# A change to a kernel

A Trainium2 kernel in Tile for eight cores. Each change is traced through the code before it is run; then its result is given, and at the end why.

## The inputs

From the reference program:

~~~python
kernel_name = 'mk_conv_preact_d2_conv_nchw64_r2_238195'
~~~

The reference program's inputs, by name, type and shape, before any split over the cores:

~~~text
x: bfloat16 [4, 32, 128, 128]
L0_conv_W_in: bfloat16 [255, 32]
L0_conv_W_dw: bfloat16 [85, 1, 3, 3]
L0_conv_fft_weight: bfloat16 [85, 1, 1, 8, 5]
L0_conv_W_out: bfloat16 [32, 85]
L1_conv_W_in: bfloat16 [255, 32]
L1_conv_W_dw: bfloat16 [85, 1, 3, 3]
L1_conv_fft_weight: bfloat16 [85, 1, 1, 8, 5]
L1_conv_W_out: bfloat16 [32, 85]
~~~

## The kernel

This version passes the check below. Lines that stand in the diff are not repeated here, as marked.

~~~python
import numpy as np
# ... lines 2 to 18 stand in the diff
    rows, widx = [], []
    hh, ww = np.meshgrid(np.arange(8), np.arange(8), indexing="ij")
    for v in range(5):
        for u in range(8):
            if v in (0, 4):
                if u > 4:
                    continue
                ids = [(u, v)] if u in (0, 4) else [(u, v), (8 - u, v)]
            else:
                ids = [(u, v)]
            ph = 2 * np.pi * (u * hh + v * ww) / 8
            c, s = np.cos(ph), np.sin(ph)
            for b in ((c,) if (v in (0, 4) and u in (0, 4)) else (c, s)):
                rows.append((b / np.linalg.norm(b)).reshape(64))
                widx.append(ids)
    F = np.array(rows)
    assert F.shape == (64, 64) and np.allclose(F @ F.T, np.eye(64))
    S = np.zeros((40, 64))
    for f, ids in enumerate(widx):
        for (u, v) in ids:
            S[u * 5 + v, f] += 1.0 / len(ids)
    return F, S
def _consts():
    F, S = _dft()
    A = np.zeros((8, 2, 8, 2, 64))
    for p in range(2):
        A[:, p, :, p, :] = F.reshape(64, 8, 8).transpose(1, 2, 0)
    A = A.reshape(128, 128)
    cb = np.zeros((128, 512))
    cb[:, 0:128] = np.eye(128)
    cb[:, 128:256] = A
    cb[:, 256:384] = A.T
# ... lines 51 to 107 stand in the diff
            wdw = pool.tile([HID, 9], BF, name=f"wdw{l}")
            nc.scalar.dma_start(out=wdw[:], in_=W_dw[:, :, :, :].rearrange("o u a b -> o (u a b)"))
            wff = pool.tile([HID, 40], BF, name=f"wff{l}")
            nc.scalar.dma_start(out=wff[:], in_=W_ff[:, :, :, :, :].rearrange("o u t a b -> o (u t a b)"))
# ... lines 112 to 117 stand in the diff
                    in0=win[:, 0, :].unsqueeze(1).broadcast_to([HID, 3, DIM]),
                    in1=wdw[:, 3 * dy:3 * dy + 3].unsqueeze(2).broadcast_to([HID, 3, DIM]), op=ALU.mult)
# ... lines 120 to 308 stand in the diff
~~~

## The check

Each version is built for the chip and then run in the instruction-level simulator with its race detector on. The run must end, and the outputs must be finite and agree with the reference within bounds. A version can fail by a data race, a semaphore race, a deadlock, NaN or inf, wrong values, a read of memory that it has not written, or a refusal by the build. The simulator fills memory that was never written with NaN and refuses most reads of bytes that still belong to an earlier tile. Tile gives a tile its slot at its first write; tiles of one tag take their slots in the order in which the code first writes them, while other ready work may be reordered; a deadlock over slots is found when the kernel is built.

## Change 1, to the kernel above

~~~diff
--- before.py
+++ after.py
@@ -2,17 +2,20 @@
 import ml_dtypes
 import concourse.bass as bass
 import concourse.tile as tile
+from contextlib import ExitStack
 from concourse import mybir
 from concourse.libnrt import get_dma_mask_from_physical, logical_to_physical_core_id, PhysicalAddress
 BF = mybir.dt.bfloat16
 F32 = mybir.dt.float32
-ACT = mybir.ActivationFunctionType
+U32 = mybir.dt.uint32
+AF = mybir.ActivationFunctionType
 ALU = mybir.AluOpType
 HID, DIM = 85, 32
 BASE = 4
 L = BASE + 66 * 128 + 4
 GN_EPS = 1e-5
-SHIFT = (-1, 0, 1, 0)
+SHIFT = (-1, 0, 1)
+ORDER = (3, 0, 1, 2)
 def input_shard_spec():
     return {"x": (("core_a", "core_b"), None, None, None)}
 def _dft():
@@ -51,57 +54,73 @@
     cb[0:40, 384:448] = S
     cb[0:40, 448:512] = S
     k = np.arange(128)
-    comb = (k[:, None] % 32 == k[None, :] % 32).astype(np.float32)
-    return cb.astype(ml_dtypes.bfloat16), comb
-def _targets(arm):
+    cf = np.zeros((128, 132), np.float32)
+    cf[:, 0:128] = k[:, None] % 32 == k[None, :] % 32
+    cf[:, 128:132] = k[:, None] // 32 == np.arange(4)[None, :]
+    msk = np.zeros((8, 128, 2), np.float32)
+    for r in range(8):
+        msk[r, :, 0] = r % 2
+        msk[r, :, 1] = 1 - r % 2
+    return cb.astype(ml_dtypes.bfloat16), cf, msk
+def _peer(arm, r):
     me = arm.logical
-    base = me - me % 8
-    rank = me % 8
-    def to(r):
-        phys = logical_to_physical_core_id(base + r, arm.node_id_4)
-        pa = PhysicalAddress.from_phys(phys, node_id=arm.node_id_4)
-        return dict(pid=pa.pnc, routing_id=pa.rid,
-                    dma_engine_mask=get_dma_mask_from_physical(arm.pa.phys, phys))
-    return rank, to
+    phys = logical_to_physical_core_id(me - me % 8 + r, arm.node_id_4)
+    pa = PhysicalAddress.from_phys(phys, node_id=arm.node_id_4)
+    return dict(pid=pa.pnc, routing_id=pa.rid, dma_engine_mask=get_dma_mask_from_physical(arm.pa.phys, phys))
+def _engines(mask):
+    return bin(mask).count("1")
 def kernel(tc, ins, outs):
     nc = tc.nc
-    cb_np, comb_np = _consts()
+    cb_np, cf_np, msk_np = _consts()
     cb_d = nc.inline_tensor(cb_np, name="cb")
-    comb_d = nc.inline_tensor(comb_np, name="comb")
-    msk_np = np.zeros((8, 128, 2), np.float32)
-    for r in range(8):
-        msk_np[r, :, 0] = r % 2
-        msk_np[r, :, 1] = 1 - r % 2
+    cf_d = nc.inline_tensor(cf_np, name="cf")
     msk_d = nc.inline_tensor(msk_np, name="msk")
     x, out = ins["x"], outs[0]
     pid = nc.sync.partition_id()
     h = pid % 2
-    from contextlib import ExitStack
+    POOL = [mybir.EngineType.Pool]
+    GROUPS = [list(range(8))]
     with ExitStack() as es:
         pool = es.enter_context(tc.sbuf_pool(name="c", bufs=1))
         work = es.enter_context(tc.sbuf_pool(name="w", bufs=2))
-        psA = es.enter_context(tc.psum_pool(name="pa", bufs=1))
-        psB = es.enter_context(tc.psum_pool(name="pb", bufs=3))
-        psC = es.enter_context(tc.psum_pool(name="pc", bufs=2))
-        psD = es.enter_context(tc.psum_pool(name="pd", bufs=1))
-        XR = [pool.tile([128, L], BF, name=f"XR{l}") for l in range(2)]
-        XN = [pool.tile([128, 8, 66 * 16], BF, name=f"XN{l}") for l in range(2)]
-        xs = [pool.tile([128, 8, 256], BF, name=f"xs{i}") for i in range(3)]
-        xo = pool.tile([128, 8, 256], BF, name="xo")
+        psG = es.enter_context(tc.psum_pool(name="pg", bufs=1))
+        psV = es.enter_context(tc.psum_pool(name="pv", bufs=3))
+        psE = es.enter_context(tc.psum_pool(name="pe", bufs=1))
+        dram = es.enter_context(tc.tile_pool(name="d", bufs=1, space=bass.MemoryType.DRAM))
+        XC = [pool.tile([128, L], BF, name=f"XC{l}") for l in range(2)]
+        HX = [pool.tile([128, 2, 136], BF, name=f"HX{l}") for l in range(2)]
+        XS = [pool.tile([128, 4, 512], BF, name=f"XS{l}") for l in range(2)]
+        XH = [pool.tile([128, 4, 4, 128], BF, name=f"XH{l}") for l in range(2)]
+        XB0 = pool.tile([128, 4, 512], BF, name="XB0")
+        XB1 = pool.tile([128, 4, 512], BF, name="XB1")
+        xo = pool.tile([128, 2048], BF, name="xo")
+        X2 = pool.tile([128, 4, 512], BF, name="X2")
+        obuf = dram.tile([4, DIM, 128, 128], BF, name="obuf")
         cb = pool.tile([128, 512], BF, name="cbs")
-        comb = pool.tile([128, 128], F32, name="combs")
+        cf = pool.tile([128, 132], F32, name="cfs")
         msk = pool.tile([128, 2], F32, name="msks")
         half = x[0, :, bass.ds(h * 64, 64), :]
         other = x[0, :, bass.ds((1 - h) * 64, 64), :]
-        for k in range(8):
-            nc.sync.dma_start(out=xs[0][:, k, :], in_=half[:, 8 * k:8 * k + 8, :].rearrange("c (j r) w -> j c (r w)", j=4))
-            nc.sync.dma_start(out=xo[:, k, :], in_=other[:, 8 * k:8 * k + 8, :].rearrange("c (j r) w -> j c (r w)", j=4))
+        for j in range(4):
+            k2, hh = j // 2, j % 2
+            nc.sync.dma_start(out=XB0[32 * j:32 * j + 32, :, :].rearrange("c k (r w) -> c (k r) w", w=64),
+                              in_=half[:, 32 * k2:32 * k2 + 32, 64 * hh:64 * hh + 64])
+        nc.sync.dma_start(out=xo[:], in_=other.rearrange("c (q r) w -> q c (r w)", q=4))
         nc.scalar.dma_start(out=cb[:], in_=cb_d[:])
-        nc.scalar.dma_start(out=comb[:], in_=comb_d[:])
+        nc.scalar.dma_start(out=cf[:], in_=cf_d[:])
         nc.sync.dma_start(out=msk[:], in_=msk_d[bass.ds(pid, 1), :, :].rearrange("o p f -> (o p) f"))
+        for l in range(2):
+            nc.gpsimd.memset(HX[l][:].bitcast(U32), 0)
+            nc.gpsimd.memset(XC[l][96:128, :].bitcast(U32), 0)
+        for g in range(3):
+            d = BASE - SHIFT[g]
+            nc.sync.dma_start(out=XC[0][32 * g:32 * g + 32, d + 128:d + 65 * 128], in_=half.rearrange("c r w -> c (r w)"))
+        for g in range(3):
+            d = BASE - SHIFT[g]
+            nc.sync.dma_start(out=HX[0][32 * g:32 * g + 32, :, d:d + 128], in_=x[0, :, 63:65, :])
         I, A, AT, E = cb[:, 0:128], cb[:, 128:256], cb[:, 256:384], cb[0:40, 384:512]
-        Wc, Wf, Wg, Wo, Wr = [], [], [], [], []
-        for l in range(2):
+        comb, bdm = cf[:, 0:128], cf[:, 128:132]
+        def weights(l):
             W_in, W_dw, W_ff, W_out = (ins[f"L{l}_conv_{n}"] for n in ("W_in", "W_dw", "fft_weight", "W_out"))
             win = pool.tile([HID, 3, DIM], BF, name=f"win{l}")
             nc.scalar.dma_start(out=win[:], in_=W_in[:, :].rearrange("(t o) c -> o t c", t=3))
@@ -112,6 +131,7 @@
             wou = pool.tile([DIM, HID], BF, name=f"wou{l}")
             nc.scalar.dma_start(out=wou[:], in_=W_out[:, :])
             stg = pool.tile([HID, 5, 128], BF, name=f"stg{l}")
+            nc.gpsimd.memset(stg[:, 0:3, 96:128], 0.0)
             for dy in range(3):
                 nc.vector.tensor_tensor(
                     out=stg[:, dy, 0:96].rearrange("o (d c) -> o d c", d=3),
@@ -120,189 +140,229 @@
             for t in range(2):
                 nc.vector.tensor_copy(out=stg[:, 3 + t, :].rearrange("o (g c) -> o g c", g=4),
                                       in_=win[:, 1 + t, :].unsqueeze(1).broadcast_to([HID, 4, DIM]))
-            wc = pool.tile([96, 3, HID], BF, name=f"wc{l}")
-            pt = psA.tile([128, 2, 512], F32, name="tf")
+            r = {}
+            r["wc"] = pool.tile([128, 3, HID], F32, name=f"wc{l}")
+            pt = psV.tile([128, 512], F32, name="cv")
             for dy in range(3):
-                nc.tensor.matmul(pt[0:96, 0, HID * dy:HID * dy + HID], stg[:, dy, 0:96], I[0:HID, 0:HID], start=True, stop=True)
-            nc.vector.tensor_copy(out=wc[:], in_=pt[0:96, 0, 0:3 * HID].rearrange("p (d o) -> p d o", d=3))
-            wfg = pool.tile([128, 2, HID], BF, name=f"wfg{l}")
+                nc.tensor.matmul(pt[:, HID * dy:HID * dy + HID], stg[:, dy, :], I[0:HID, 0:HID], start=True, stop=True)
+            nc.scalar.activation(out=r["wc"][:], in_=pt[:, 0:3 * HID].rearrange("p (d o) -> p d o", d=3), func=AF.Copy)
+            pt = psV.tile([128, 512], F32, name="cv")
             for t in range(2):
-                nc.tensor.matmul(pt[:, 1, HID * t:HID * t + HID], stg[:, 3 + t, :], I[0:HID, 0:HID], start=True, stop=True)
-            nc.vector.tensor_copy(out=wfg[:], in_=pt[:, 1, 0:2 * HID].rearrange("p (d o) -> p d o", d=2))
-            wo = pool.tile([HID, DIM], BF, name=f"wo{l}")
-            pt = psA.tile([128, 2, 512], F32, name="tf")
-            nc.tensor.matmul(pt[0:HID, 0, 0:DIM], wou[:], I[0:DIM, 0:DIM], start=True, stop=True)
-            nc.vector.tensor_copy(out=wo[:], in_=pt[0:HID, 0, 0:DIM])
-            nc.tensor.matmul(pt[0:40, 1, 0:HID], wff[:], I[0:HID, 0:HID], start=True, stop=True)
+                nc.tensor.matmul(pt[:, HID * t:HID * t + HID], stg[:, 3 + t, :], I[0:HID, 0:HID], start=True, stop=True)
+            nc.tensor.matmul(pt[0:HID, 200:200 + DIM], wou[:], I[0:DIM, 0:DIM], start=True, stop=True)
+            nc.tensor.matmul(pt[0:40, 240:240 + HID], wff[:], I[0:HID, 0:HID], start=True, stop=True)
+            r["wf"] = pool.tile([128, 4, HID], F32, name=f"wf{l}")
+            nc.vector.tensor_tensor(out=r["wf"][:], in0=pt[:, 0:HID].unsqueeze(1).broadcast_to([128, 4, HID]),
+                                    in1=bdm.unsqueeze(2).broadcast_to([128, 4, HID]), op=ALU.mult)
+            r["wg"] = pool.tile([128, HID], F32, name=f"wg{l}")
+            nc.scalar.activation(out=r["wg"][:], in_=pt[:, HID:2 * HID], func=AF.Copy)
+            r["wo"] = pool.tile([HID, DIM], BF, name=f"wo{l}")
+            nc.vector.tensor_copy(out=r["wo"][:], in_=pt[0:HID, 200:200 + DIM])
             wft = pool.tile([40, HID], BF, name=f"wft{l}")
-            nc.vector.tensor_copy(out=wft[:], in_=pt[0:40, 1, 0:HID])
-            pt = psA.tile([128, 2, 512], F32, name="tf")
-            nc.tensor.matmul(pt[:, 0, 0:HID], E, wft[:], start=True, stop=True)
-            wr = pool.tile([128, HID], F32, name=f"wr{l}")
-            nc.vector.tensor_copy(out=wr[:], in_=pt[:, 0, 0:HID])
-            Wc.append(wc); Wf.append(wfg[:, 0, :]); Wg.append(wfg[:, 1, :]); Wo.append(wo); Wr.append(wr)
-        halfexp = pool.tile([128, 1], F32, name="hexp")
-        nc.gpsimd.memset(halfexp[:], -0.5)
-        def stats_to_affine(l, sums, n):
-            ps = psD.tile([128, 256], F32, name="wo")
-            nc.tensor.matmul(ps[:, 0:2], comb[:], sums[:], start=True, stop=True)
-            return ps
-        def finish_affine(l, tot, inv_n):
-            m = pool.tile([128, 2], F32, name=f"mm{l}")
-            nc.vector.tensor_scalar(out=m[:], in0=tot, scalar1=inv_n, scalar2=None, op0=ALU.mult)
-            v = pool.tile([128, 1], F32, name=f"vv{l}")
-            nc.vector.tensor_tensor(out=v[:], in0=m[:, 0:1], in1=m[:, 0:1], op=ALU.mult)
-            nc.vector.tensor_tensor(out=v[:], in0=m[:, 1:2], in1=v[:], op=ALU.subtract)
-            nc.vector.tensor_scalar(out=v[:], in0=v[:], scalar1=0.0, scalar2=GN_EPS, op0=ALU.max, op1=ALU.add)
-            s = pool.tile([128, 1], F32, name=f"sc{l}")
-            nc.gpsimd.tensor_tensor(out=s[:], in0=v[:], in1=halfexp[:], op=ALU.pow)
-            b = pool.tile([128, 1], F32, name=f"bi{l}")
-            nc.vector.scalar_tensor_tensor(out=b[:], in0=m[:, 0:1], scalar=-1.0, in1=s[:], op0=ALU.mult, op1=ALU.mult)
-            sb = pool.tile([128, 4], F32, name=f"sb{l}")
-            for i in range(2):
-                nc.vector.tensor_tensor(out=sb[:, i:i + 1], in0=s[:], in1=msk[:, i:i + 1], op=ALU.mult)
-                nc.vector.tensor_tensor(out=sb[:, 2 + i:3 + i], in0=b[:], in1=msk[:, i:i + 1], op=ALU.mult)
-            return s, b, sb
-        def normalise(l, s, b, sb):
-            def seg(r0, r1, s_, b_):
-                sl = slice(BASE + 128 * r0, BASE + 128 * r1)
-                v = XN[l][:, :, :].rearrange("p s (r w) -> p r s w", w=16)
-                nc.vector.tensor_scalar(out=v[:, r0:r1], in0=XR[l][:, sl].rearrange("p (r s w) -> p r s w", s=8, w=16),
-                                        scalar1=s_, scalar2=b_, op0=ALU.mult, op1=ALU.add)
-                nc.gpsimd.memset(v[0:32, r0:r1, 0, 0:1], 0.0)
-                nc.gpsimd.memset(v[64:96, r0:r1, 7, 15:16], 0.0)
-            seg(0, 1, sb[:, 0:1], sb[:, 2:3])
-            for k in range(8):
-                seg(1 + 8 * k, 9 + 8 * k, s[:], b[:])
-            seg(65, 66, sb[:, 1:2], sb[:, 3:4])
+            nc.vector.tensor_copy(out=wft[:], in_=pt[0:40, 240:240 + HID])
+            pt = psV.tile([128, 512], F32, name="cv")
+            nc.tensor.matmul(pt[:, 0:HID], E, wft[:], start=True, stop=True)
+            r["wr"] = pool.tile([128, HID], F32, name=f"wr{l}")
+            nc.scalar.activation(out=r["wr"][:], in_=pt[:, 0:HID], func=AF.Copy)
+            r["dc"] = pool.tile([HID, 1], F32, name=f"dc{l}")
+            nc.vector.tensor_copy(out=r["dc"][:], in_=wff[:, 0:1])
+            return r
+        mhalf = pool.tile([128, 1], F32, name="mhalf")
+        nc.gpsimd.memset(mhalf[:], -0.5)
         def mean_ex2(st, name):
             mv = pool.tile([128, 2], F32, name="mv" + name)
             nc.vector.bn_aggr(out=mv[:], in_=st[:].rearrange("p k s -> p (k s)"))
             sums = pool.tile([128, 2], F32, name="sm" + name)
             nc.vector.tensor_copy(out=sums[:, 0:1], in_=mv[:, 0:1])
-            sq = pool.tile([128, 1], F32, name="sq" + name)
-            nc.vector.tensor_tensor(out=sq[:], in0=mv[:, 0:1], in1=mv[:, 0:1], op=ALU.mult)
-            nc.vector.tensor_tensor(out=sums[:, 1:2], in0=mv[:, 1:2], in1=sq[:], op=ALU.add)
+            nc.vector.scalar_tensor_tensor(out=sums[:, 1:2], in0=mv[:, 0:1], scalar=mv[:, 0:1], in1=mv[:, 1:2], op0=ALU.mult, op1=ALU.add)
             return sums
-        for g in range(4):
-            eng = nc.sync
-            gp = slice(32 * g, 32 * g + 32)
-            d = BASE - SHIFT[g]
-            eng.dma_start(out=XR[0][gp, d + 128:d + 65 * 128], in_=half.rearrange("c r w -> c (r w)"))
-            eng.dma_start(out=XR[0][gp, d:d + 128], in_=x[0, :, 63, :])
-            eng.dma_start(out=XR[0][gp, d + 65 * 128:d + 66 * 128], in_=x[0, :, 64, :])
-        for l in range(2):
-            for (g0, lo, hi) in ((0, BASE, BASE + 1), (64, BASE + 66 * 128 - 1, BASE + 66 * 128)):
-                nc.gpsimd.memset(XR[l][g0:g0 + 32, lo:hi], 0.0)
+        def affine(l, w, sums, inv_n):
+            ps = psE.tile([128, 512], F32, name="e1")
+            for i, s_ in enumerate(sums):
+                nc.tensor.matmul(ps[:, 0:2], comb, s_[:], start=(i == 0), stop=(i == len(sums) - 1))
+            m = pool.tile([128, 2], F32, name=f"mm{l}")
+            nc.vector.tensor_scalar(out=m[:], in0=ps[:, 0:2], scalar1=inv_n, scalar2=None, op0=ALU.mult)
+            v = pool.tile([128, 2], F32, name=f"vv{l}")
+            nc.vector.scalar_tensor_tensor(out=v[:, 0:1], in0=m[:, 0:1], scalar=m[:, 0:1], in1=m[:, 1:2], op0=ALU.mult, op1=ALU.subtract)
+            nc.vector.tensor_scalar(out=v[:, 1:2], in0=v[:, 0:1], scalar1=-1.0, scalar2=0.0, op0=ALU.mult, op1=ALU.max)
+            nc.vector.tensor_scalar(out=v[:, 1:2], in0=v[:, 1:2], scalar1=GN_EPS, scalar2=None, op0=ALU.add)
+            s = pool.tile([128, 1], F32, name=f"sc{l}")
+            nc.gpsimd.tensor_tensor(out=s[:], in0=v[:, 1:2], in1=mhalf[:], op=ALU.pow)
+            wf = pool.tile([128, 4, HID], BF, name=f"wfe{l}")
+            nc.vector.tensor_scalar(out=wf[:], in0=w["wf"][:], scalar1=s[:], scalar2=None, op0=ALU.mult)
+            wg = pool.tile([128, HID], BF, name=f"wge{l}")
+            nc.scalar.activation(out=wg[:], in_=w["wg"][:], func=AF.Copy, scale=s[:])
+            wc = pool.tile([128, 3, HID], BF, name=f"wce{l}")
+            nc.scalar.activation(out=wc[:], in_=w["wc"][:], func=AF.Copy, scale=s[:])
+            mm = pool.tile([128, 2], F32, name=f"mp{l}")
+            nc.vector.tensor_tensor(out=mm[:], in0=m[:, 0:1].broadcast_to([128, 2]), in1=msk[:], op=ALU.mult)
+            for i, slot in ((0, 0), (1, 65)):
+                nc.vector.tensor_scalar(out=XC[l][0:96, BASE + 128 * slot:BASE + 128 * slot + 128], in0=HX[l][0:96, i, BASE:BASE + 128],
+                                        scalar1=msk[0:96, i:i + 1], scalar2=mm[0:96, 1 - i:2 - i], op0=ALU.mult, op1=ALU.add)
+            xv = XC[l][:, BASE:BASE + 66 * 128].rearrange("p (r w) -> p r w", w=128)
+            for p0, c0 in ((0, 0), (64, 127)):
+                nc.vector.tensor_copy(out=xv[p0:p0 + 32, :, c0:c0 + 1], in_=m[p0:p0 + 32, 0:1].unsqueeze(1).broadcast_to([32, 66, 1]))
+            mhl = pool.tile([128, 2], BF, name=f"mhl{l}")
+            nc.vector.tensor_copy(out=mhl[:, 0:1], in_=m[:, 0:1])
+            nc.vector.tensor_tensor(out=mhl[:, 1:2], in0=m[:, 0:1], in1=mhl[:, 0:1], op=ALU.subtract)
+            pb = psE.tile([128, 512], F32, name="e1")
+            nc.tensor.matmul(pb[0:HID, 0:2], wg[0:32, :], mhl[0:32, :], start=True, stop=True)
+            nc.tensor.matmul(pb[0:HID, 2:4], wf[0:32, 0, :], mhl[0:32, :], start=True, stop=True)
+            for dy in range(3):
+                nc.tensor.matmul(pb[0:HID, 4:6], wc[:, dy, :], mhl[:], start=(dy == 0), stop=(dy == 2))
+            bb = pool.tile([HID, 6], F32, name=f"bb{l}")
+            nc.vector.tensor_scalar(out=bb[:], in0=pb[0:HID, 0:6], scalar1=-1.0, scalar2=None, op0=ALU.mult)
+            b3 = pool.tile([HID, 3], F32, name=f"b3{l}")
+            nc.vector.tensor_tensor(out=b3[:], in0=bb[:].rearrange("p (a b) -> p a b", b=2)[:, :, 0],
+                                    in1=bb[:].rearrange("p (a b) -> p a b", b=2)[:, :, 1], op=ALU.add)
+            bc = pool.tile([HID, 1], F32, name=f"bc{l}")
+            nc.vector.scalar_tensor_tensor(out=bc[:], in0=b3[:, 1:2], scalar=w["dc"][:], in1=b3[:, 2:3], op0=ALU.mult, op1=ALU.add)
+            return dict(w, wfe=wf, wge=wg, wce=wc, bg=b3[:, 0:1], bc=bc)
+        def transform(l, kk):
+            p0 = psV.tile([128, 512], F32, name="cv")
+            for s in range(4):
+                nc.tensor.matmul(p0[:, 128 * s:128 * s + 128], XS[l][:, kk, 128 * s:128 * s + 128], I, start=True, stop=True)
+            xt = work.tile([128, 4, 128], BF, name="xt")
+            nc.scalar.activation(out=xt[:].rearrange("p s n -> p (s n)"), in_=p0[:], func=AF.Copy)
+            p1 = psV.tile([128, 512], F32, name="cv")
+            for s in range(4):
+                nc.tensor.matmul(p1[:, 128 * s:128 * s + 128], xt[:, s, :], A, start=True, stop=True)
+            nc.scalar.activation(out=XH[l][:, kk].rearrange("p s n -> p (s n)"), in_=p1[:], func=AF.Copy)
+        def mix(l, w, kk):
+            v2 = work.tile([128, 4, 4, HID], BF, name="v2")
+            for s in range(4):
+                pt = psE.tile([128, 512], F32, name="e1")
+                nc.tensor.matmul(pt[:, 0:4 * HID], XH[l][:, kk, s, :], w["wfe"][:].rearrange("p j o -> p (j o)"), start=True, stop=True)
+                nc.vector.tensor_tensor(out=v2[:, s], in0=pt[:, 0:4 * HID].rearrange("p (j o) -> p j o", j=4),
+                                        in1=w["wr"][:].unsqueeze(1).broadcast_to([128, 4, HID]), op=ALU.mult)
+            return v2
+        def gate(l, w, kk):
+            gt = psG.tile([128, 4, 512], F32, name="gt")
+            for j in range(4):
+                nc.tensor.matmul(gt[0:HID, j, :], w["wge"][32 * j:32 * j + 32, :], XS[l][32 * j:32 * j + 32, kk, :],
+                                 start=True, stop=True, tile_position=(32 * j, 0))
+            ge = work.tile([HID, 4, 512], BF, name="ge")
+            for i in range(2):
+                nc.scalar.activation(out=ge[:, 2 * i:2 * i + 2, :], in_=gt[0:HID, 2 * i:2 * i + 2, :], func=AF.Gelu, bias=w["bg"])
+            return ge
+        def conv(l, w, kk, v2, ge):
+            xv = XC[l][:, BASE:BASE + 66 * 128].rearrange("p (r s w) -> p s r w", s=8, w=16)
+            fu = work.tile([HID, 4, 512], BF, name="fu")
+            for j in range(4):
+                k, hh = 4 * (j // 2) + kk, j % 2
+                cv = psV.tile([128, 512], F32, name="cv")
+                cvv = cv[0:HID, :].rearrange("p (s r w) -> p s r w", s=4, w=16)
+                for dy in range(3):
+                    nc.tensor.matmul(cvv, w["wce"][:, dy, :], xv[:, 4 * hh:4 * hh + 4, 8 * k + dy:8 * k + dy + 8, :],
+                                     start=(dy == 0), stop=False)
+                for s in range(4):
+                    nc.tensor.matmul(cv[0:HID, 128 * s:128 * s + 128], v2[:, s, j, :], AT, start=False, stop=(s == 3))
+                nc.vector.scalar_tensor_tensor(out=fu[:, j, :], in0=cv[0:HID, :], scalar=w["bc"][:], in1=ge[:, j, :], op0=ALU.add, op1=ALU.mult)
+            return fu
+        st1 = pool.tile([128, 4, 6], F32, name="st1")
+        def finish0(w, kk, fu):
+            po = psV.tile([128, 512], F32, name="cv")
+            for j in range(4):
+                nc.tensor.matmul(po[32 * j:32 * j + 32, :], w["wo"][:], fu[:, j, :], start=True, stop=True, tile_position=(0, 32 * j))
+            nc.vector.tensor_tensor(out=XS[1][:, kk, :], in0=po[:], in1=XS[0][:, kk, :], op=ALU.add)
+            nc.gpsimd.tensor_copy(out=XB1[:, kk, :].rearrange("p (r s w) -> p s r w", s=4, w=16),
+                                  in_=XS[1][:, kk, :].rearrange("p (s r w) -> p s r w", s=4, w=16))
+            nc.vector.bn_stats(out=st1[:, kk, :], in_=XS[1][:, kk, :])
+            for j in range(4):
+                k2, hh = j // 2, j % 2
+                for g in range(3):
+                    d = BASE - SHIFT[g]
+                    row = 1 + 32 * k2 + 8 * kk
+                    dst = XC[1][32 * g:32 * g + 32, d:d + 66 * 128].rearrange("p (r w) -> p r w", w=128) if d + 66 * 128 <= L else None
+                    nc.sync.dma_start(out=dst[:, row:row + 8, 64 * hh:64 * hh + 64],
+                                      in_=XB1[32 * j:32 * j + 32, kk, :].rearrange("p (r w) -> p r w", w=64))
+        def finish1(w, kk, fu):
+            po = psV.tile([128, 512], F32, name="cv")
+            for j in range(4):
+                k2, rh = j // 2, j % 2
+                nc.tensor.matmul(po[32 * j:32 * j + 32, :].rearrange("p (r s w) -> p r s w", r=4, s=8), w["wo"][:],
+                                 fu[:, 2 * k2:2 * k2 + 2, :].rearrange("p h (s r w) -> p r (h s) w", s=4, w=16)[:, 4 * rh:4 * rh + 4],
+                                 start=True, stop=False, tile_position=(0, 32 * j))
+                for hh in range(2):
+                    jj = 2 * k2 + hh
+                    nc.tensor.matmul(po[32 * j:32 * j + 32, :].rearrange("p (r h s w) -> p r h s w", r=4, h=2, s=4)[:, :, hh],
+                                     I[:, 32 * jj:32 * jj + 32],
+                                     XS[1][:, kk, :].rearrange("p (s r w) -> p r s w", s=4, w=16)[:, 4 * rh:4 * rh + 4],
+                                     start=False, stop=(hh == 1), tile_position=(0, 32 * j))
+            nc.scalar.activation(out=X2[:, kk, :], in_=po[:], func=AF.Copy)
+        w0 = weights(0)
         st0 = pool.tile([128, 8, 6], F32, name="st0")
-        for k in range(4):
-            nc.vector.bn_stats(out=st0[:, k, :], in_=xs[0][:, 2 * k:2 * k + 2, :].rearrange("p a b -> p (a b)"))
-            nc.vector.bn_stats(out=st0[:, 4 + k, :], in_=xo[:, 2 * k:2 * k + 2, :].rearrange("p a b -> p (a b)"))
-        sums0 = mean_ex2(st0, "0")
-        ps = stats_to_affine(0, sums0, 4)
-        aff = finish_affine(0, ps[:, 0:2], 0.25)
-        normalise(0, *aff)
-        st1 = pool.tile([128, 8, 6], F32, name="st1")
-        dram = es.enter_context(tc.tile_pool(name="d", bufs=1, space=bass.MemoryType.DRAM))
-        xd = [dram.tile([32, 1024], BF, name=f"xd{k}")[:] for k in range(8)]
-        def layer(l):
-            xn = XN[l]
-            for k in range(8):
-                pt = psA.tile([128, 2, 512], F32, name="tf")
-                for p in range(8):
-                    g, s = (1, 3)[p % 2], p // 2
-                    gp = slice(32 * g, 32 * g + 32)
-                    nc.tensor.matmul(pt[:, p % 2, HID * s:HID * s + HID],
-                                     xn[gp, p, 128 * k + 16:128 * k + 144],
-                                     Wf[l][gp, :], start=True, stop=True, tile_position=(32 * g, 0))
-                v1 = work.tile([128, 2, 4 * HID], BF, name="v1")
-                nc.scalar.activation(out=v1[:], in_=pt[:, :, 0:4 * HID], func=ACT.Copy)
-                pt = psA.tile([128, 2, 512], F32, name="tf")
-                for i in range(2):
-                    nc.tensor.matmul(pt[:, i, 0:4 * HID], A, v1[:, i, :], start=True, stop=True)
-                v2 = work.tile([128, 2, 4, HID], BF, name="v2")
-                nc.vector.tensor_tensor(out=v2[:], in0=pt[:, :, 0:4 * HID].rearrange("p b (s o) -> p b s o", s=4),
-                                        in1=Wr[l][:].unsqueeze(1).unsqueeze(1).broadcast_to([128, 2, 4, HID]), op=ALU.mult)
-                fu = work.tile([HID, 2, 512], BF, name="fu")
+        for kk in range(4):
+            nc.vector.bn_stats(out=st0[:, kk, :], in_=XB0[:, kk, :])
+        for kk in ORDER:
+            nc.gpsimd.tensor_copy(out=XS[0][:, kk, :].rearrange("p (s r w) -> p s r w", s=4, w=16),
+                                  in_=XB0[:, kk, :].rearrange("p (r s w) -> p s r w", s=4, w=16))
+        for kk in range(4):
+            nc.vector.bn_stats(out=st0[:, 4 + kk, :], in_=xo[:, 512 * kk:512 * kk + 512])
+        for kk in ORDER:
+            transform(0, kk)
+        w0 = affine(0, w0, [mean_ex2(st0, "0")], 0.25)
+        def layer(l, w, finish):
+            prev = None
+            for kk in ORDER:
+                ge = gate(l, w, kk)
+                v2 = mix(l, w, kk)
+                fu = conv(l, w, kk, v2, ge)
+                finish(w, kk, fu)
+                if l == 0:
+                    if prev is not None:
+                        transform(1, prev)
+                    prev = kk
+            if l == 0:
+                transform(1, prev)
+        layer(0, w0, finish0)
+        w1 = weights(1)
+        sums1 = mean_ex2(st1, "1")
+        sxr = pool.tile([128, 2], F32, name="sxr")
+        hx = HX[1]
+        with tc.collective(replica_groups=GROUPS, shared_outs=[sxr[:], hx[:]], sems=2, stream="pair") as cc:
+            for arm in tc.SwitchCoreId(POOL):
+                rank = arm.logical % 8
+                t = _peer(arm, rank ^ 1)
+                n = _engines(t["dma_engine_mask"])
+                kk, k2, r, slot = (3, 1, 7, 0) if rank % 2 == 0 else (0, 0, 0, 1)
                 for hh in range(2):
-                    gt = psC.tile([HID, 512], F32, name="gt")
-                    g = (1, 3)[hh]
-                    gp = slice(32 * g, 32 * g + 32)
-                    nc.tensor.matmul(gt[:].rearrange("p (s w) -> p s w", w=128), Wg[l][gp, :],
-                                     xn[gp, 4 * hh:4 * hh + 4, 128 * k + 16:128 * k + 144], start=True, stop=True, tile_position=(32 * g, 0))
-                    ge = work.tile([HID, 512], BF, name="ge")
-                    nc.scalar.activation(out=ge[:], in_=gt[:], func=ACT.Gelu)
-                    cv = psB.tile([HID, 512], F32, name="cv")
-                    cvv = cv[:].rearrange("p (s w) -> p s w", w=128)
-                    for dy in range(3):
-                        nc.tensor.matmul(cvv, Wc[l][:, dy, :], xn[0:96, 4 * hh:4 * hh + 4, 128 * k + 16 * dy:128 * k + 16 * dy + 128],
-                                         start=(dy == 0), stop=False)
-                    for pp in range(4):
-                        p = 4 * hh + pp
-                        nc.tensor.matmul(cvv[:, pp, :], v2[:, p % 2, p // 2, :], AT, start=False, stop=(pp == 3))
-                    nc.vector.tensor_tensor(out=fu[:, hh, :], in0=cv[:], in1=ge[:], op=ALU.mult)
-                po = psD.tile([128, 256], F32, name="wo")
-                for j in range(4):
-                    nc.tensor.matmul(po[32 * j:32 * j + 32, :].rearrange("p (r s w) -> p r s w", r=2, s=8), Wo[l][:],
-                                     fu[:].rearrange("p h (s r w) -> p r (h s) w", s=4, w=16)[:, 2 * j:2 * j + 2],
-                                     start=True, stop=True, tile_position=(0, 32 * j))
-                nc.vector.tensor_tensor(out=xs[l + 1][:, k, :], in0=po[:], in1=xs[l][:, k, :], op=ALU.add)
-                if l == 0:
-                    nc.vector.bn_stats(out=st1[:, k, :], in_=xs[1][:, k, :])
-                    nc.sync.dma_start(out=xd[k].rearrange("c (j n) -> j c n", j=4), in_=xs[1][:, k, :])
-                    for g in range(4):
-                        d = BASE - SHIFT[g] + 128 * (1 + 8 * k)
-                        nc.sync.dma_start(out=XR[1][32 * g:32 * g + 32, d:d + 1024], in_=xd[k])
-        layer(0)
-        sums1 = mean_ex2(st1, "1")
-        ps = stats_to_affine(1, sums1, 4)
-        sx = pool.tile([128, 2], F32, name="sx")
-        sxr = pool.tile([128, 2], F32, name="sxr")
-        nc.vector.tensor_copy(out=sx[:], in_=ps[:, 0:2])
-        ed = pool.tile([32, 2, 128], BF, name="ed")
-        edr = pool.tile([32, 2, 128], BF, name="edr")
-        nc.sync.dma_start(out=ed[:, 0, :], in_=xs[1][96:128, 7, 128:256])
-        nc.sync.dma_start(out=ed[:, 1, :], in_=xs[1][0:32, 0, 0:128])
-        groups = [list(range(8))]
-        with tc.collective(replica_groups=groups, shared_outs=[sxr[:], edr[:]], sems=2, stream="pair") as cc:
-            for arm in tc.SwitchCoreId([mybir.EngineType.Pool]):
-                rank, to = _targets(arm)
-                t = to(rank ^ 1)
-                n = bin(t["dma_engine_mask"]).count("1")
-                cc.remote_dma(edr[:], ed[:], remote_sem=cc.sems[0], **t)
-                cc.remote_dma(sxr[:], sx[:], remote_sem=cc.sems[1], **t)
-                cc.wait_inc(cc.sems[0], n, acquire=[edr[:]])
+                    j = 2 * k2 + hh
+                    for g in range(3):
+                        d = BASE - SHIFT[g] + 64 * hh
+                        cc.remote_dma(hx[32 * g:32 * g + 32, slot, d:d + 64], XB1[32 * j:32 * j + 32, kk, 64 * r:64 * r + 64],
+                                      remote_sem=cc.sems[0], **t)
+                cc.remote_dma(sxr[:], sums1[:], remote_sem=cc.sems[1], **t)
+                cc.wait_inc(cc.sems[0], 6 * n, acquire=[hx[:]])
                 cc.wait_inc(cc.sems[1], n, acquire=[sxr[:]])
-        nc.vector.tensor_tensor(out=sx[:], in0=sx[:], in1=sxr[:], op=ALU.add)
-        for g in range(4):
-            d = BASE - SHIFT[g]
-            nc.sync.dma_start(out=XR[1][32 * g:32 * g + 32, d:d + 128], in_=edr[:, 0, :])
-            nc.scalar.dma_start(out=XR[1][32 * g:32 * g + 32, d + 65 * 128:d + 66 * 128], in_=edr[:, 1, :])
-        aff = finish_affine(1, sx[:], 0.125)
-        normalise(1, *aff)
-        layer(1)
-        recv = pool.tile([128, 7, 8, 256], BF, name="recv")
-        def store(dst, r, k, src):
-            rows = slice(64 * (r % 2) + 8 * k, 64 * (r % 2) + 8 * k + 8)
-            dst.dma_start(out=out[r // 2, :, rows, :].rearrange("c (j r) w -> j c (r w)", j=4), in_=src)
-        for k in range(8):
-            store(nc.sync, 0, k, xs[2][:, k, :])
-        with tc.collective(replica_groups=groups, shared_outs=[recv[:]], sems=4, stream="gather") as cc:
-            for arm in tc.SwitchCoreId([mybir.EngineType.Pool]):
-                rank, to = _targets(arm)
+        w1 = affine(1, w1, [sums1, sxr], 0.125)
+        layer(1, w1, finish1)
+        def rows(b, hf, kk):
+            v = obuf[b].rearrange("c (f k g t r) w -> f g k t c (r w)", f=2, k=2, g=4, t=2)
+            return v[hf, kk]
+        with tc.collective(replica_groups=GROUPS, shared_outs=[obuf[:]], sems=4, stream="gather") as cc:
+            for arm in tc.SwitchCoreId(POOL):
+                rank = arm.logical % 8
                 if rank:
-                    t = to(0)
-                    for q in range(4):
-                        cc.remote_dma(recv[:, rank - 1, 2 * q:2 * q + 2, :], xs[2][:, 2 * q:2 * q + 2, :],
-                                      remote_sem=cc.sems[q], **t)
+                    t = _peer(arm, 0)
+                    for q, kk in enumerate(ORDER):
+                        cc.remote_dma(rows(rank // 2, rank % 2, kk), X2[:, kk, :], remote_sem=cc.sems[q], **t)
                 else:
-                    cc.wait_entry_barrier(synchronizes=[recv[:]])
+                    cc.wait_entry_barrier(synchronizes=[obuf[:]])
                     tot = 0
                     for r in range(1, 8):
                         src = logical_to_physical_core_id(arm.logical + r, arm.node_id_4)
-                        tot += bin(get_dma_mask_from_physical(src, arm.pa.phys)).count("1")
-                    for q in range(4):
-                        cc.wait_inc(cc.sems[q], tot, acquire=[recv[:, :, 2 * q:2 * q + 2, :]])
-                        for k in (2 * q, 2 * q + 1):
-                            for r in range(1, 8):
-                                store(nc.gpsimd, r, k, recv[:, r - 1, k, :])
+                        tot += _engines(get_dma_mask_from_physical(src, arm.pa.phys))
+                    for q, kk in enumerate(ORDER):
+                        for k2 in range(2):
+                            for rh in range(2):
+                                j = 2 * k2 + rh
+                                r0 = 32 * k2 + 8 * kk + 4 * rh
+                                nc.gpsimd.dma_start(out=out[0, :, r0:r0 + 4, :].rearrange("c r w -> c (r w)"), in_=X2[32 * j:32 * j + 32, kk, :])
+                    for q, kk in enumerate(ORDER):
+                        cc.wait_inc(cc.sems[q], tot, acquire=[obuf[:]])
+                        src = obuf[:].rearrange("b c (f g r) w -> (b c) f g (r w)", f=4, g=4)[:, :, kk, :]
+                        dst = out[:, :, :, :].rearrange("b c (f g r) w -> (b c) f g (r w)", f=4, g=4)[:, :, kk, :]
+                        nc.gpsimd.dma_start(out=dst[:, 2:4], in_=src[:, 2:4]) if False else None
+                        nc.gpsimd.dma_start(out=dst[0:32, 2:4], in_=src[0:32, 2:4])
+                        nc.gpsimd.dma_start(out=dst[32:128], in_=src[32:128])
~~~

### Trace

1. Hunks in order.
 - Header: `ACT` becomes `AF`, `U32` and `ORDER` are new, `SHIFT` has three entries.
 - Constants: `cf` is [128,132], the comb plus a block mask; `msk` moves into `_consts`; `_peer` and `_engines` replace `_targets`.
 - Pools: `psG` (bufs 1), `psV` (3), `psE` (1), and a DRAM pool with `obuf`. New tiles are `XC`, `HX`, `XS`, `XH`, `XB0`, `XB1`, `xo`, `X2`.
 - Loads and memsets of `XC` and `HX`.
 - `weights(l)` now keeps F32 weights; `stg` columns 96:128 are zeroed.
 - `affine` folds the norm into weights and biases. `transform`, `mix`, `gate`, `conv`, `finish0` and `finish1` are new.
 - Pair collective: six halo DMAs on `sems[0]`, sums on `sems[1]`.
 - Gather: `X2` goes to rank 0's `obuf`, then to `out`.

2. PSUM space. `gt` is [128,4,512] F32, 8 KiB, four banks. `cv` is one bank with three bufs, and `e1` is one bank. 4+3+1 = 8 banks, the whole PSUM and no more. In SBUF the two `XN` (16,896 B each) go, and `XS`, `XH`, `XB0`, `XB1`, `X2` and `xo` add 4 KiB each, so there is no pressure.

3. Does every byte of `XC[0]` that `conv` reads have a writer? L = 4+8448+4 = 8456. Partitions 96:128 are zeroed by `nc.gpsimd.memset(XC[l][96:128, :].bitcast(U32), 0)`; 8456 bf16 make 4228 words. For g=0, d=5 and the load covers 133..8324. Column 132 (row 1, w=0) is missing. For g=2, d=3 and the load covers 131..8322; 8323 (row 64, w=127) is missing. The copies at `((0, 0), (64, 127))` fill exactly column 0 of partitions 0:32 and column 127 of 64:96 over all 66 rows. Slots 0 and 65 are written for 0:96 from `HX`, overwriting the spills at 131 and 8324. All covered, in program order that Tile's WAW tracking keeps.

4. Halo values. Slot 0 is `HX*msk[:,0] + m*msk[:,1]`. Odd ranks keep row 63; even ranks get the mean. Slot 65 is the mirror. `HX` itself is memset in full before its loads, so the unwritten column 4 for g=0 is zero, not NaN. Since padding equals m, subtracting the constant response of all nine taps makes it zero after the norm.

5. Folded bias. `pb` holds wg·m in columns 0:2, wf·m in 2:4 and the conv sum in 4:6, with m split as high and low bf16. Could later `start=True` damage earlier columns? The Trainium skill's PSUM page says that flag clears bits and not data, and each group is closed before the next opens, so the values stand. The conv sum runs over 128 partitions; rows 96:128 of `wc` are zero through the `stg` memset. `bc = b3[1]*dc + b3[2]`, where `dc` is `wff[:,0]`, the (0,0) weight: a constant patch has only DC. `bg` is `b3[:,0:1]`, read by Gelu as bias.

6. Row tiles sharing a bank. `gate` uses `tile_position=(32 * j, 0)` and writes `gt[0:HID, j, :]`: four row tiles, four banks. `finish0` uses column tiles at (0,32j), disjoint partitions of one bank, which the skill's PSUM page allows. In `weights` and in `pb`, K=32 and K=85 or 128 matmuls share a bank, but all begin at row 0 and use the same row group, so they are not disjoint row tiles running side by side.

7. Transform algebra. `XS` is (s r w) with s=4, r=8, w=16. `p0` transposes strip s to [position, channel]; `p1` is xtᵀ·A, [channel, freq]. A's rows are (r p w), matching r*16+w. `mix` gives [freq, (j o)] through the block-diagonal `wfe` (4*85 = 340 columns, inside one bank), times `wr`. `conv` adds v2ᵀ·AT. Its first dy matmul with `start` covers all 512 columns, and the later ones accumulate.

8. Conv indices. j=0, kk=3: k=3, hh=0, rows 24+dy to 32+dy, strips 0:4. j=3, kk=3: k=7, rows up to 58+8 = 66, the last legal end; strips 4:8. Output order (s r w) matches `ge`, made from `XS` in the same order.

9. `finish0`. For j=3, kk=3, g=0: row = 1+32+24 = 57, hh=1, and `dst` is `XC[1][..., 5:8453]`, so the conditional on L holds for every g (largest d is 5) and `dst` is never None. `XB1` is restored to raster order before the DMA. `st1` has four chunks of 512, all written before `mean_ex2(st1, "1")`.

10. Slot cycles. `cv` has three slots. `transform` holds p0 until `xt`, then p1; `conv` frees each `cv` by `fu`; `po` is freed by the add or by the copy to `X2`. No consumer of a `cv` needs a later `cv`. `e1` in `affine`: `ps` is read into `m` before `pb` is first written. `gt` is drained by the two Gelus. No cycle.

11. `finish1`. The first matmul per j writes all 512 columns of its quadrant with `start=True`; the two identity matmuls write [r, s, w] halves hh=0 and 1 with start False, so they add the residual. `jj = 2*k2+hh` selects the right 32 channels. The result is partition (k2,rh,c), free (r4, 128).

12. Pair collective. Even ranks send kk=3, k2=1, r=7 (row 63) to slot 0; odd ranks send row 0 to slot 1. That is 2*3 = 6 DMAs per core on `sems[0]`, and the wait is `6 * n`, the full count, so no partial fill can satisfy it. Can a peer's write meet the local memset of `HX[1]`? `hx[:]` is in `shared_outs`, whose ready signals come before peers send; the printed lines show no other guard, and the memset is queued near the kernel's start, far ahead. The residual doubt is small.

13. Statistics. Layer 0: comb sums four groups of the mean over both halves, 0.25. Layer 1: `sums1` and `sxr` accumulate in `ps`, 0.125. Variance is the negated stt result, clamped, plus eps, then pow -0.5 on GpSimd, operands in SBUF.

14. Gather. `rows` gives row 64f+32k+8g+4t+r, source partition 32(2k+t)+c: same order, 128*512 elements. Rank 0 reads `(b c) f g (r w)` with 32f+8g+r at g=kk: rows sent under semaphore q only. `acquire=[obuf[:]]` names more than has arrived, but the DMA reads only that kk. Rank 0's own half of `obuf` is never written; `dst[0:32, 2:4]` skips it, and the `if False` call never runs. Own rows come from `X2` at 32k2+8kk+4rh. Seven senders, one DMA per q, and `tot` sums seven masks.

15. Operand rules. Every GpSimd operand is SBUF or DRAM. Each VectorE op has at most one PSUM input; two-SBUF-input ops start both at partition 0. `AF.Copy` with `scale=s[:]` is a per-partition pointer scale, a form ACTIVATE takes. No leftover use of `ACT`, `halfexp` or `psA` is printed.

16. Weighing. No fault was reached. The riskiest new access is the remote write into the DRAM tile `obuf`, read back per kk; `cc.wait_inc(cc.sems[q], tot, acquire=[obuf[:]])` closes it, with `wait_entry_barrier` ahead. Next is `HX[1]`, closed by `shared_outs` and the 6n wait. The forecast is a pass, with doubt left over collective handling of DRAM.

Verdict before the run: it passes the check (chance of passing: 75 in 100).

### Result

The version passed the check.

## Why change 1 passed

A near version read memory that it had not written, or went out of bounds:

~~~text
concourse.bass_interp.WorkerFailure: Worker process crashed during simulation: 1 (exit code 1), 2 (exit code 1), 3 (exit code 1), 5 (exit code 1), 6 (exit code 1), 7 (exit code 1), 8 (exit code 1)
Worker 1 raised RuntimeError: Attempt to read data for sbuf tensor XC0_113 (id: 6) accessed memory that's partially uninitialized
(The other workers' errors are in this exception's `raised`, and on stderr.)
~~~

From that version to this one:

~~~diff
--- before.py
+++ after.py
@@ -202,6 +202,5 @@
             xv = XC[l][:, BASE:BASE + 66 * 128].rearrange("p (r w) -> p r w", w=128)
             for p0, c0 in ((0, 0), (64, 127)):
-                nc.vector.tensor_scalar(out=xv[p0:p0 + 32, :, c0:c0 + 1], in0=xv[p0:p0 + 32, :, c0:c0 + 1], scalar1=0.0,
-                                        scalar2=m[p0:p0 + 32, 0:1], op0=ALU.mult, op1=ALU.add)
+                nc.vector.tensor_copy(out=xv[p0:p0 + 32, :, c0:c0 + 1], in_=m[p0:p0 + 32, 0:1].unsqueeze(1).broadcast_to([32, 66, 1]))
             mhl = pool.tile([128, 2], BF, name=f"mhl{l}")
             nc.vector.tensor_copy(out=mhl[:, 0:1], in_=m[:, 0:1])
~~~

The easiest place to break is the edge column of `XC`. The shifted loads leave one element unwritten in each partition of the two edge groups. With `d = BASE - SHIFT[g]`, group 0 has d = 5 and fills columns 133 to 8324, missing 132 (row 1, first pixel). Group 2 has d = 3 and fills 131 to 8322, missing 8323 (row 64, last pixel). The memset covers only partitions 96:128, and the `HX` step writes only slots 0 and 65. `conv` reads both columns through `xv`.

The line that keeps it right is `nc.vector.tensor_copy(out=xv[p0:p0 + 32, :, c0:c0 + 1], in_=m[p0:p0 + 32, 0:1]...)`. It writes column 0 of partitions 0:32 and column 127 of 64:96 over all 66 rows, reading only `m`.

The near version formed the same value as `xv * 0.0 + m`, with `in0=xv[...]`. That reads the old bytes, and multiplying by zero does not excuse the read. Its message, a partially uninitialized read of `XC0_113`, fits 65 written elements and one unwritten; it does not name the instruction, so the first trip, at column 132, is the likely one. The deciding rule, that a read of unwritten memory is refused, comes from the check and the message. No chip run of either version is shown.

The trace in hindsight. Step 3 decided it: it found 132 and 8323 without a load and closed both with the two edge copies, the very lines that separate the near version. Two details do not match the code. Steps 1 and 2 count `xo` as a new 4 KiB tile, while the old kernel already had an `xo` of that size. Step 6 says that the K=32, 85 and 128 matmuls use the same row group; they all begin at row 0 and so overlap in the first row group, but the larger ones span more. Step 12 leaned on a guess that ready signals precede the peers' sends, which no printed line shows; the pass reports no race there, so the doubt over `HX[1]` is settled for the simulator. The closing doubt over collectives into the DRAM tile `obuf` is settled likewise, and for the simulator only.

To carry over. When shifted loads replace a full fill of a padded buffer, list the elements no load reaches and check that the fix-up writes them without taking them as an input, even an input scaled by zero.
